# Per-feature-pair memsets between the embedding gathers on the GpSimd queue, with a scratch tensor for them

A Trainium2 kernel in raw Bass, reviewed for correctness before it was run.

## The reference

~~~python
import numpy as np
import jax
import jax.numpy as jnp
def _softmax(x, axis=-1):
    return jax.nn.softmax(x, axis=axis)
def _gelu(x):
    return jax.nn.gelu(x, approximate=True)
def _silu(x):
    return jax.nn.silu(x)
def _sigmoid(x):
    return jax.nn.sigmoid(x)
def _layernorm(x, axis=-1, eps=1e-05):
    m = jnp.mean(x, axis=axis, keepdims=True)
    v = jnp.var(x, axis=axis, keepdims=True)
    return (x - m) / jnp.sqrt(v + eps)
def _scatter_add(tgt, idx, src, axis=0):
    return tgt.at[idx].add(src)
def _segment_sum(src, seg, n):
    return jax.ops.segment_sum(src, seg, n)
kernel_name = 'mk_rec_standalone_d1_rec_r8_5958ae'
def setup_inputs(seed: int=0):
    np.random.seed(seed)
    _w = jnp.asarray
    def _rec_inputs():
        import jax
        import jax.numpy as jnp
        _rk = jax.random.key(seed)
        r_dense = -0.00338568 + 1.0005 * jax.random.normal(jax.random.fold_in(_rk, 1), (2048, 13), jnp.float32)
        r_sparse_idx = jnp.stack([jax.random.randint(jax.random.fold_in(jax.random.fold_in(_rk, 2), 0), (2048,), 2, 12500, jnp.int32), jax.random.randint(jax.random.fold_in(jax.random.fold_in(_rk, 2), 1), (2048,), 1, 99999, jnp.int32), jax.random.randint(jax.random.fold_in(jax.random.fold_in(_rk, 2), 2), (2048,), 0, 12500, jnp.int32), jax.random.randint(jax.random.fold_in(jax.random.fold_in(_rk, 2), 3), (2048,), 5, 12500, jnp.int32), jax.random.randint(jax.random.fold_in(jax.random.fold_in(_rk, 2), 4), (2048,), 20, 99993, jnp.int32), jax.random.randint(jax.random.fold_in(jax.random.fold_in(_rk, 2), 5), (2048,), 0, 99993, jnp.int32), jax.random.randint(jax.random.fold_in(jax.random.fold_in(_rk, 2), 6), (2048,), 2, 99999, jnp.int32), jax.random.randint(jax.random.fold_in(jax.random.fold_in(_rk, 2), 7), (2048,), 2, 99995, jnp.int32), jax.random.randint(jax.random.fold_in(jax.random.fold_in(_rk, 2), 8), (2048,), 0, 99999, jnp.int32), jax.random.randint(jax.random.fold_in(jax.random.fold_in(_rk, 2), 9), (2048,), 2, 99986, jnp.int32), jax.random.randint(jax.random.fold_in(jax.random.fold_in(_rk, 2), 10), (2048,), 4, 99999, jnp.int32), jax.random.randint(jax.random.fold_in(jax.random.fold_in(_rk, 2), 11), (2048,), 15, 99999, jnp.int32), jax.random.randint(jax.random.fold_in(jax.random.fold_in(_rk, 2), 12), (2048,), 0, 99989, jnp.int32), jax.random.randint(jax.random.fold_in(jax.random.fold_in(_rk, 2), 13), (2048,), 5, 99990, jnp.int32), jax.random.randint(jax.random.fold_in(jax.random.fold_in(_rk, 2), 14), (2048,), 2, 99996, jnp.int32), jax.random.randint(jax.random.fold_in(jax.random.fold_in(_rk, 2), 15), (2048,), 3, 99994, jnp.int32), jax.random.randint(jax.random.fold_in(jax.random.fold_in(_rk, 2), 16), (2048,), 0, 99998, jnp.int32), jax.random.randint(jax.random.fold_in(jax.random.fold_in(_rk, 2), 17), (2048,), 13, 99998, jnp.int32), jax.random.randint(jax.random.fold_in(jax.random.fold_in(_rk, 2), 18), (2048,), 10, 12498, jnp.int32), jax.random.randint(jax.random.fold_in(jax.random.fold_in(_rk, 2), 19), (2048,), 0, 99999, jnp.int32), jax.random.randint(jax.random.fold_in(jax.random.fold_in(_rk, 2), 20), (2048,), 0, 99995, jnp.int32), jax.random.randint(jax.random.fold_in(jax.random.fold_in(_rk, 2), 21), (2048,), 1, 99998, jnp.int32), jax.random.randint(jax.random.fold_in(jax.random.fold_in(_rk, 2), 22), (2048,), 1, 99997, jnp.int32), jax.random.randint(jax.random.fold_in(jax.random.fold_in(_rk, 2), 23), (2048,), 2, 99989, jnp.int32), jax.random.randint(jax.random.fold_in(jax.random.fold_in(_rk, 2), 24), (2048,), 6, 12500, jnp.int32), jax.random.randint(jax.random.fold_in(jax.random.fold_in(_rk, 2), 25), (2048,), 2, 99995, jnp.int32)], axis=1)
        return (r_dense, r_sparse_idx)
    r_dense, r_sparse_idx = _rec_inputs()
    def _L0_rec_setup():
        import jax, jax.numpy as jnp
        import numpy as np
        B, NF, D, V, NDENSE = (2048, 26, 64, 12500, 13)
        key = jax.random.key(seed)
        ks = jax.random.split(key, 16)
        s = 0.05
        return {'dense': jax.random.normal(ks[0], (B, NDENSE), jnp.float32), 'sparse_idx': jax.random.randint(ks[1], (B, NF), 0, V), 'emb_tables': jax.random.normal(ks[2], (NF, V, D), jnp.float32) * s, 'dw1': jax.random.normal(ks[3], (NDENSE, D), jnp.float32) * s, 'db1': jnp.zeros((D,), jnp.float32), 'dw2': jax.random.normal(ks[4], (D, D), jnp.float32) * s, 'db2': jnp.zeros((D,), jnp.float32), 'ow1': jax.random.normal(ks[5], ((NF + 1) * D + NF * (NF + 1) // 2, 512), jnp.float32) * s, 'ob1': jnp.zeros((512,), jnp.float32), 'ow2': jax.random.normal(ks[6], (512, 256), jnp.float32) * s, 'ob2': jnp.zeros((256,), jnp.float32), 'ow3': jax.random.normal(ks[7], (256, 128), jnp.float32) * s, 'ob3': jnp.zeros((128,), jnp.float32), 'ow4': jax.random.normal(ks[8], (128, 1), jnp.float32) * s, 'ob4': jnp.zeros((1,), jnp.float32)}
    _L0_rec_all = _L0_rec_setup()
    _L0_rec_in = {k: v for k, v in _L0_rec_all.items() if k in ('emb_tables', 'dw1', 'db1', 'dw2', 'db2', 'ow1', 'ob1', 'ow2', 'ob2', 'ow3', 'ob3', 'ow4', 'ob4')}
    del _L0_rec_all
    return {'r_dense': r_dense, 'r_sparse_idx': r_sparse_idx, 'L0_rec_emb_tables': _L0_rec_in['emb_tables'], 'L0_rec_dw1': _L0_rec_in['dw1'], 'L0_rec_db1': _L0_rec_in['db1'], 'L0_rec_dw2': _L0_rec_in['dw2'], 'L0_rec_db2': _L0_rec_in['db2'], 'L0_rec_ow1': _L0_rec_in['ow1'], 'L0_rec_ob1': _L0_rec_in['ob1'], 'L0_rec_ow2': _L0_rec_in['ow2'], 'L0_rec_ob2': _L0_rec_in['ob2'], 'L0_rec_ow3': _L0_rec_in['ow3'], 'L0_rec_ob3': _L0_rec_in['ob3'], 'L0_rec_ow4': _L0_rec_in['ow4'], 'L0_rec_ob4': _L0_rec_in['ob4']}
def reference(r_dense, r_sparse_idx, L0_rec_emb_tables, L0_rec_dw1, L0_rec_db1, L0_rec_dw2, L0_rec_db2, L0_rec_ow1, L0_rec_ob1, L0_rec_ow2, L0_rec_ob2, L0_rec_ow3, L0_rec_ob3, L0_rec_ow4, L0_rec_ob4):
    import jax
    import jax.numpy as jnp
    def _L0_rec_ref(dense, sparse_idx, emb_tables, dw1, db1, dw2, db2, ow1, ob1, ow2, ob2, ow3, ob3, ow4, ob4):
        import jax, jax.numpy as jnp
        import numpy as np
        B, NF, D, V, NDENSE = (2048, 26, 64, 12500, 13)
        h = jax.nn.relu(dense @ dw1 + db1)
        dense_emb = jax.nn.relu(h @ dw2 + db2)
        f_ids = jnp.arange(emb_tables.shape[0])[None, :]
        sparse_emb = emb_tables[f_ids, sparse_idx]
        emb = jnp.concatenate([dense_emb[:, None, :], sparse_emb], axis=1)
        inter = jnp.einsum('bfd,bgd->bfg', emb, emb)
        iu0, iu1 = jnp.triu_indices(emb.shape[1], k=1)
        pairs = inter[:, iu0, iu1]
        z = jnp.concatenate([emb.reshape(emb.shape[0], -1), pairs], axis=1)
        z = jax.nn.relu(z @ ow1 + ob1)
        z = jax.nn.relu(z @ ow2 + ob2)
        z = jax.nn.relu(z @ ow3 + ob3)
        return z @ ow4 + ob4
    y = _L0_rec_ref(r_dense, r_sparse_idx, L0_rec_emb_tables, L0_rec_dw1, L0_rec_db1, L0_rec_dw2, L0_rec_db2, L0_rec_ow1, L0_rec_ob1, L0_rec_ow2, L0_rec_ob2, L0_rec_ow3, L0_rec_ob3, L0_rec_ow4, L0_rec_ob4)
    return y
_drawn_inputs = setup_inputs
def setup_inputs(seed=0):
    import zlib
    import numpy as np
    out = dict(_drawn_inputs(seed))
    spreads = {'L0_rec_db1': (0.0, 0.1),
     'L0_rec_db2': (0.0, 0.1),
     'L0_rec_ob1': (0.0, 0.1),
     'L0_rec_ob2': (0.0, 0.1),
     'L0_rec_ob3': (0.0, 0.1)}
    factors = {}
    for name, (base, spread) in spreads.items():
        noise = np.random.default_rng([zlib.crc32(name.encode()), seed]).standard_normal(out[name].shape)
        drawn = base * np.exp(spread * noise) if base else spread * noise
        out[name] = jnp.asarray(drawn.astype(out[name].dtype))
    for name, factor in factors.items():
        out[name] = (out[name] * factor).astype(out[name].dtype)
    return out
~~~

## The kernel before

This version passed the check below.

~~~python
from contextlib import ExitStack
import numpy as np
import concourse.bass as bass
from concourse import mybir
F32 = mybir.dt.float32
I32 = mybir.dt.int32
U32 = mybir.dt.uint32
ALU = mybir.AluOpType
ACT = mybir.ActivationFunctionType
P = 128
GROUPS = [(0, 4), (4, 8), (8, 12), (12, 13)]
BATCHES = [(0, 4), (4, 8), (8, 12), (12, 14), (14, 15), (15, 16)]
LAST = BATCHES[-1][0]
LAST_GROUPS = [(0, 4), (4, 8), (8, 10), (10, 12), (12, 13)]
def kernel_body(
    nc: bass.Bass,
    dense_t: bass.AP,
    idx: bass.AP,
    first: bass.AP,
    table: bass.AP,
    dw1: bass.AP,
    dw2: bass.AP,
    ow1: bass.AP,
    ow1_pairs: bass.AP,
    ow2: bass.AP,
    ow3: bass.AP,
    ow4: bass.AP,
    biases: bass.AP,
    ident: bass.AP,
    out: bass.AP,
    V: int,
):
    ND, B = dense_t.shape
    D = dw1.shape[1]
    H1, H2, H3 = ow1.shape[1], ow2.shape[1], ow3.shape[1]
    TILES = B // P
    NF = idx.shape[2]
    NP = NF // 2
    SLOTS = NF + 1
    NDELTA = (SLOTS - 1) // 2
    NPAIR = SLOTS * NDELTA
    QUAD = 32
    PC = 3
    PR = ow1_pairs.shape[0] // PC
    M1, M2 = H1 // P, H2 // P
    CHUNK = 512
    RING = 4
    NG = len(GROUPS)
    N = max(b - a for a, b in BATCHES) * P
    SETS = P // QUAD
    HALF = QUAD // 2
    GCOLS = SETS * SLOTS
    assert PR * PC >= NPAIR + 1 and PR <= P and 2 * D == P and H3 == P and H1 == CHUNK and GROUPS[-1][1] == NP
    assert TILES == BATCHES[-1][1] == 16
    with ExitStack() as ctx:
        def sb(name, shape, dt=F32):
            return ctx.enter_context(nc.sbuf_tensor(name, shape, dt))
        def psum(name, shape):
            return ctx.enter_context(nc.psum_tensor(name, shape, F32))
        def sem(name):
            return ctx.enter_context(nc.semaphore(name))
        tr_ps = psum("tr_ps", [P, 2, CHUNK])
        gram_ps = psum("gram_ps", [P, SETS, CHUNK])
        l1_ps = [psum(f"l1_ps{i}", [P, CHUNK]) for i in range(2)]
        first_sb = sb("first_sb", [P, 2, NF], I32)
        idx_raw = sb("idx_raw", [P, TILES, NF], I32)
        wrap = sb("wrap", [P, TILES, NF])
        idx_f = sb("idx_f", [P, TILES, NF])
        rows = sb("rows", [P, TILES, NF], U32)
        emb = sb("emb", [P, RING, NP, 2 * D])
        feat = [sb(f"feat{i}", [P, NP, P]) for i in range(2)]
        slots = [sb(f"slots{i}", [P, HALF, SETS, QUAD]) for i in range(2)]
        gram_c = sb("gram_c", [P, QUAD, SLOTS])
        gram_b = [sb(f"gram_b{i}", [P, SLOTS + NDELTA, QUAD]) for i in range(2)]
        pairs_b = [sb(f"pairs_b{i}", [P, PC * PR]) for i in range(2)]
        pairs = [sb(f"pairs{i}", [PR, PC, P]) for i in range(2)]
        dense_sb = sb("dense_sb", [ND, B])
        dense_h = sb("dense_h", [D, B])
        dense_e = sb("dense_e", [D, B])
        dw1_sb = sb("dw1_sb", [ND, D])
        dw2_sb = sb("dw2_sb", [D, D])
        w1_sb = sb("w1_sb", [P, NP, H1])
        w1d_sb = sb("w1d_sb", [D, H1])
        w1p_sb = sb("w1p_sb", [PR, PC, H1])
        w2_sb = sb("w2_sb", [P, M1, H2])
        w3_sb = sb("w3_sb", [P, M2, H3])
        w4_sb = sb("w4_sb", [P, 1])
        bias_sb = sb("bias_sb", [P, 6])
        ident_sb = sb("ident_sb", [P, P])
        h1 = [sb(f"h1_{i}", [P, H1]) for i in range(2)]
        h1t = [sb(f"h1t{i}", [P, M1, N]) for i in range(2)]
        h2 = sb("h2", [P, M2, N])
        h3 = sb("h3", [P, N])
        y = sb("y", [1, B])
        OB2, OB3, DB1, DB2, OB4 = 0, M2, M2 + 1, M2 + 2, M2 + 3
        first_in = sem("first_in")
        idx_in = sem("idx_in")
        dense_w_in = sem("dense_w_in")
        ident_in = sem("ident_in")
        w1_in = [sem(f"w1_in{n}") for n in range(NG)]
        w1d_in = sem("w1d_in")
        w1p_in = sem("w1p_in")
        w234_in = sem("w234_in")
        gathered = [[sem(f"gathered{r}_{n}") for n in range(NG)] for r in range(RING)]
        last_gathered = [sem(f"last_gathered{i}") for i in range(2)]
        out_stored = sem("out_stored")
        idx_step = sem("idx_step")
        rows_in = sem("rows_in")
        consts_in = sem("consts_in")
        dense1_done = sem("dense1_done")
        dense2_done = sem("dense2_done")
        dense_h_ready = sem("dense_h_ready")
        dense_e_ready = sem("dense_e_ready")
        transposed = sem("transposed")
        feat_act = sem("feat_act")
        feat_dve = sem("feat_dve")
        dense_slot = sem("dense_slot")
        slots_act = sem("slots_act")
        slots_dve = sem("slots_dve")
        gram_done = sem("gram_done")
        gram_copied = sem("gram_copied")
        gram_turned = sem("gram_turned")
        gram_ext = sem("gram_ext")
        pairs_picked = sem("pairs_picked")
        pairs_turned = sem("pairs_turned")
        pairs_in = sem("pairs_in")
        l1_done = sem("l1_done")
        h1_ready = sem("h1_ready")
        h1_turned = sem("h1_turned")
        h1t_ready = sem("h1t_ready")
        l2_done = sem("l2_done")
        l3_done = sem("l3_done")
        l4_done = sem("l4_done")
        upper_out = sem("upper_out")
        last_two = sem("last_two")
        last_moved = sem("last_moved")
        last_low = sem("last_low")
        last_high = sem("last_high")
        last_pairs_in = [sem(f"last_pairs_in{c}") for c in range(PC)]
        last_ext = sem("last_ext")
        last_l1 = sem("last_l1")
        last_h1 = sem("last_h1")
        last_l2 = sem("last_l2")
        last_h2 = [sem(f"last_h2_{k}") for k in range(M2)]
        last_l3 = sem("last_l3")
        last_h3 = sem("last_h3")
        last_l4 = sem("last_l4")
        last_y = sem("last_y")
        w1_dram = ow1[D:D + NP * P, :].rearrange("(k p) n -> p k n", p=P)
        block = ctx.enter_context(nc.Block())
        def end_stage(t):
            if 4 <= t < 12:
                return divmod(t - 4, 4)
            return {12: (2, 0), 13: (2, 2), 14: (3, 2)}.get(t)
        def mid_stages(t):
            return {13: [(2, 1)], 14: [(2, 3), (3, 0), (3, 1)]}.get(t, [])
        def groups(t):
            return LAST_GROUPS if t == LAST else GROUPS
        def out_count(stage):
            return 4 * stage[0] + stage[1] + 1
        def upper_ps(b, s):
            if b == 3 and s < 2:
                return gram_ps[:, 2 + s, :]
            if b == 4:
                return l1_ps[0][:] if s == 1 else gram_ps[:, 3, :]
            return tr_ps[:, 1, :]
        def last_ps(s):
            return l1_ps[0][:] if s == 1 else tr_ps[:, 0 if s == 2 else 1, :]
        def two_ps(h, part):
            return ((tr_ps[:, 1, :], gram_ps[:, 3, :]), (l1_ps[0][:], tr_ps[:, 0, :]))[h][part]
        def two_move(h, part, q):
            rows_q = slice(q * QUAD, (q + 1) * QUAD)
            n = HALF // 2
            src = two_ps(h, part)[rows_q, 0:n * 2 * SLOTS].rearrange("p (j c g) -> p j c g", c=2, g=SLOTS)[:, :, q - 2, :]
            dst = gram_ps[rows_q, h, part * n * QUAD:(part + 1) * n * QUAD].rearrange(
                "p (j g) -> p j g", g=QUAD)[:, :, 0:SLOTS]
            return dst, src
        def last_turned(c):
            return (tr_ps[0:PR, 0, 0:P], tr_ps[0:PR, 1, 0:P], l1_ps[0][0:PR, 0:P])[c]
        def upper_cols(b):
            return (BATCHES[b][1] - BATCHES[b][0]) * P
        @block.sync
        def _(sp):
            sp.dma_start(first_sb[:], first).then_inc(first_in, 16)
            sp.dma_start(ident_sb[:], ident).then_inc(ident_in, 16)
            sp.dma_start(w1d_sb[:], ow1[0:D, :]).then_inc(w1d_in, 16)
            for n, (a, b) in enumerate(GROUPS):
                sp.dma_start(w1_sb[:, a:b, :], w1_dram[:, a:b, :]).then_inc(w1_in[n], 16)
            sp.dma_start(w1p_sb[:], ow1_pairs.rearrange("(c r) n -> r c n", r=PR)).then_inc(w1p_in, 16)
            sp.dma_start(w2_sb[:], ow2.rearrange("(k p) n -> p k n", p=P)).then_inc(w234_in, 16)
            sp.dma_start(w3_sb[:], ow3.rearrange("(k p) n -> p k n", p=P)).then_inc(w234_in, 16)
            sp.dma_start(w4_sb[:], ow4).then_inc(w234_in, 16)
            for b, (a, e) in enumerate(BATCHES):
                if a == LAST:
                    sp.wait_ge(last_y, 1)
                else:
                    sp.wait_ge(upper_out, 4 * b + 4)
                sp.dma_start(out[a * P:e * P, :].rearrange("b o -> o b"), y[:, a * P:e * P]).then_inc(out_stored, 16)
            sp.wait_ge(out_stored, 16 * len(BATCHES))
        @block.gpsimd
        def _(pool):
            for t in range(TILES):
                pool.wait_ge(rows_in, min(t, 1) + 1)
                for n, (a, b) in enumerate(GROUPS):
                    if t >= 1:
                        pool.wait_ge(transposed, t * NG + (-2, 0, 1, 2)[n])
                    for c in range(2 * a, 2 * b):
                        pool.indirect_dma_start(
                            out=emb[:, t % RING, c // 2, c % 2 * D:(c % 2 + 1) * D], out_offset=None, in_=table,
                            in_offset=bass.IndirectOffsetOnAxis(ap=rows[:, t, c:c + 1], axis=0),
                        ).then_inc(last_gathered[(c // 2 - a) // 2] if t == LAST and n == 2 else gathered[t % RING][n], 16)
        @block.vector
        def _(dve):
            step = 0
            for a, b in ((0, 1), (1, TILES)):
                if a == 0:
                    dve.wait_ge(first_in, 16)
                    r = first_sb[:, 1:2, :]
                else:
                    dve.wait_ge(idx_in, 16)
                    r = idx_raw[:, a:b, :]
                w, f = wrap[:, a:b, :], idx_f[:, a:b, :]
                base = first_sb[:, 0:1, :].to_broadcast([P, b - a, NF])
                nc.vector.tensor_scalar(w, r, 0.0, float(V), ALU.is_lt, ALU.mult).then_inc(idx_step, 1)
                dve.wait_ge(idx_step, step + 1)
                nc.vector.scalar_tensor_tensor(out=f, in0=r, scalar=float(-V), in1=w,
                                               op0=ALU.max, op1=ALU.add).then_inc(idx_step, 1)
                dve.wait_ge(idx_step, step + 2)
                nc.vector.scalar_tensor_tensor(out=rows[:, a:b, :], in0=f, scalar=float(V - 1), in1=base,
                                               op0=ALU.min, op1=ALU.add).then_inc(rows_in, 1)
                step += 2
            for i in range(2):
                nc.vector.memset(slots[i][:, :, :, SLOTS:QUAD], 0.0).then_inc(consts_in, 1)
                nc.vector.memset(pairs_b[i][:, NPAIR:NPAIR + 1], 1.0).then_inc(consts_in, 1)
                nc.vector.memset(pairs_b[i][:, NPAIR + 1:PC * PR], 0.0).then_inc(consts_in, 1)
            dve.wait_ge(dense_w_in, 4 * 16)
            def evac_features(t, n):
                a, b = groups(t)[n]
                src = tr_ps[:, n % 2, 0:(b - a) * P].rearrange("p (k c) -> p k c", c=P)
                dve.wait_ge(transposed, t * NG + n + 1)
                nc.vector.tensor_copy(feat[t % 2][:, a:b, :], src).then_inc(feat_dve, 1)
            def group_slots(t, n):
                a, b = groups(t)[n]
                dve.wait_ge(transposed, t * NG + n + 1)
                for half, base in ((0, a), (1, NP + a)):
                    src = tr_ps[half * D:(half + 1) * D, n % 2, 0:(b - a) * P].rearrange(
                        "p (k c h j) -> p h j c k", k=b - a, h=2, j=HALF)
                    for h in range(2):
                        last = nc.vector.tensor_copy(slots[t % 2][h * D:(h + 1) * D, :, :, base:base + b - a], src[:, h])
                last.then_inc(slots_dve, 1)
            def pairs_copy(t):
                dve.wait_ge(pairs_turned, t + 1)
                nc.vector.tensor_copy(pairs[t % 2][:], tr_ps[0:PR, 0, 0:PC * P].rearrange(
                    "p (c b) -> p c b", b=P)).then_inc(pairs_in, 1)
            def hidden1_turn(t):
                dve.wait_ge(h1_turned, t + 1)
                b = sum(t >= e for _, e in BATCHES)
                c = (t - BATCHES[b][0]) * P
                nc.vector.tensor_copy(h1t[b % 2][:, :, c:c + P],
                                      l1_ps[t % 2][:].rearrange("p (m b) -> p m b", b=P)).then_inc(h1t_ready, 1)
            def gram_copies(t, half):
                dve.wait_ge(gram_done, 2 * t + half + 1)
                if half == 0 and t >= 1:
                    dve.wait_ge(gram_turned, t)
                for q in (2, 3):
                    rows_q = slice(q * QUAD, (q + 1) * QUAD)
                    src = gram_ps[rows_q, :, 0:SETS * GCOLS].rearrange(
                        "p (h k) (r c g) -> p h k r c g", h=2, r=SETS, c=SETS)[:, :, :, :, q, :]
                    dst = gram_c[rows_q].rearrange("p (h w k r) g -> p h w k r g", h=2, w=2, k=2)[:, :, half]
                    last = nc.vector.tensor_copy(dst, src)
                last.then_inc(gram_copied, 1)
            def turn_gram(t):
                dve.wait_ge(gram_copied, 4 * t + 4)
                if t >= 2:
                    dve.wait_ge(pairs_picked, t - 1)
                nc.vector.transpose(gram_b[t % 2][:, 0:SLOTS, :],
                                    gram_c[:].rearrange("p i g -> p g i")).then_inc(gram_turned, 1)
            def hidden2(b):
                n = upper_cols(b)
                dve.wait_ge(l2_done, 2 * b + 2)
                nc.vector.tensor_scalar(h2[:, 1, 0:n], upper_ps(b, 1)[:, 0:n], bias_sb[:, OB2 + 1:OB2 + 2], 0.0,
                                        ALU.add, ALU.max).then_inc(upper_out, 1)
            def last_group_slots(n):
                a, b = groups(LAST)[n]
                dve.wait_ge(transposed, LAST * NG + n + 1)
                src = tr_ps[0:D, n % 2, 0:(b - a) * P].rearrange("p (k c h j) -> p h j c k", k=b - a, h=2, j=HALF)
                for h in range(2):
                    last = nc.vector.tensor_copy(slots[LAST % 2][h * D:(h + 1) * D, :, :, a:b], src[:, h])
                last.then_inc(slots_dve, 1)
            def move_twos():
                for part in range(2):
                    dve.wait_ge(last_two, 2 * part + 2)
                    for h in range(2):
                        last = nc.vector.tensor_copy(*two_move(h, part, 3))
                last.then_inc(last_moved, 1)
            def turn_last_gram():
                dve.wait_ge(gram_done, 2 * LAST + 1)
                dve.wait_ge(last_moved, 2)
                src = gram_ps[:, 0:2, :].rearrange("p k (j g) -> p g (k j)", g=QUAD)[:, 0:SLOTS, :]
                nc.vector.transpose(gram_b[LAST % 2][:, 0:SLOTS, :], src).then_inc(gram_turned, 1)
            def pick_high_pairs():
                g = gram_b[LAST % 2]
                dve.wait_ge(gram_turned, LAST + 1)
                nc.vector.tensor_copy(g[:, SLOTS:SLOTS + NDELTA, SLOTS - NDELTA:SLOTS],
                                      g[:, 0:NDELTA, SLOTS - NDELTA:SLOTS]).then_inc(last_ext, 1)
                dve.wait_ge(last_ext, 1)
                flat = g[:].rearrange("p g f -> p (g f)")
                n = NDELTA + 1
                src = bass.AP(tensor=flat.tensor, offset=flat.offset + QUAD + n * (QUAD + 1),
                              ap=[flat.ap[0], [QUAD + 1, SLOTS - n], [QUAD, NDELTA]])
                nc.vector.tensor_copy(pairs_b[LAST % 2][:, n * NDELTA:NPAIR].rearrange("p (s d) -> p s d", d=NDELTA),
                                      src).then_inc(last_high, 1)
            def last_pairs_copy(c):
                dve.wait_ge(pairs_turned, LAST + 1 + c)
                nc.vector.tensor_copy(pairs[LAST % 2][:, c, :], last_turned(c)).then_inc(last_pairs_in[c], 1)
            def last_hidden2():
                dve.wait_ge(last_l2, 2)
                nc.vector.tensor_scalar(h2[:, 1, 0:P], last_ps(1)[:, 0:P], bias_sb[:, OB2 + 1:OB2 + 2], 0.0,
                                        ALU.add, ALU.max).then_inc(last_h2[1], 1)
            for t in range(LAST):
                if t >= 1:
                    gram_copies(t - 1, 0)
                    if end_stage(t - 1) and end_stage(t - 1)[1] == 1:
                        hidden2(end_stage(t - 1)[0])
                    gram_copies(t - 1, 1)
                    turn_gram(t - 1)
                    pairs_copy(t - 1)
                evac_features(t, 1)
                group_slots(t, 1)
                if t >= 1:
                    hidden1_turn(t - 1)
                for b, s in mid_stages(t):
                    if s == 1:
                        hidden2(b)
                evac_features(t, 3)
                group_slots(t, 3)
            gram_copies(14, 0)
            gram_copies(14, 1)
            turn_gram(14)
            pairs_copy(14)
            evac_features(15, 1)
            group_slots(15, 1)
            hidden1_turn(14)
            hidden2(4)
            evac_features(15, 3)
            group_slots(15, 3)
            last_group_slots(4)
            dve.wait_ge(slots_act, 2 * LAST + 3)
            evac_features(15, 4)
            move_twos()
            turn_last_gram()
            pick_high_pairs()
            last_pairs_copy(0)
            last_pairs_copy(2)
            last_hidden2()
        @block.scalar
        def _(act):
            act.dma_start(idx_raw[:], idx).then_inc(idx_in, 16)
            act.dma_start(bias_sb[:], biases).then_inc(dense_w_in, 16)
            act.dma_start(dense_sb[:], dense_t).then_inc(dense_w_in, 16)
            act.dma_start(dw1_sb[:], dw1).then_inc(dense_w_in, 16)
            act.dma_start(dw2_sb[:], dw2).then_inc(dense_w_in, 16)
            act.wait_ge(dense_w_in, 4 * 16)
            for c in range(B // CHUNK):
                cols = slice(c * CHUNK, (c + 1) * CHUNK)
                act.wait_ge(dense1_done, c + 1)
                nc.scalar.activation(dense_h[:, cols], gram_ps[0:D, c, :], ACT.Relu,
                                     bias=bias_sb[0:D, DB1:DB1 + 1]).then_inc(dense_h_ready, 1)
            for c in range(B // CHUNK):
                cols = slice(c * CHUNK, (c + 1) * CHUNK)
                act.wait_ge(dense2_done, c + 1)
                nc.scalar.activation(dense_e[:, cols], gram_ps[0:D, c, :], ACT.Relu,
                                     bias=bias_sb[0:D, DB2:DB2 + 1]).then_inc(dense_e_ready, 1)
            act.wait_ge(dense_e_ready, B // CHUNK)
            def evac_features(t, n):
                a, b = groups(t)[n]
                src = tr_ps[:, n % 2, 0:(b - a) * P].rearrange("p (k c) -> p k c", c=P)
                act.wait_ge(transposed, t * NG + n + 1)
                nc.scalar.copy(feat[t % 2][:, a:b, :], src).then_inc(feat_act, 1)
            def group_slots(t, n):
                a, b = groups(t)[n]
                for half, base in ((0, a), (1, NP + a)):
                    src = tr_ps[half * D:(half + 1) * D, n % 2, 0:(b - a) * P].rearrange(
                        "p (k c h j) -> p h j c k", k=b - a, h=2, j=HALF)
                    for h in range(2):
                        last = nc.scalar.copy(slots[t % 2][h * D:(h + 1) * D, :, :, base:base + b - a], src[:, h])
                last.then_inc(slots_act, 1)
            def gram_copies(t, half):
                act.wait_ge(gram_done, 2 * t + half + 1)
                if half == 0 and t >= 1:
                    act.wait_ge(gram_turned, t)
                for q in (0, 1):
                    rows_q = slice(q * QUAD, (q + 1) * QUAD)
                    src = gram_ps[rows_q, :, 0:SETS * GCOLS].rearrange(
                        "p (h k) (r c g) -> p h k r c g", h=2, r=SETS, c=SETS)[:, :, :, :, q, :]
                    dst = gram_c[rows_q].rearrange("p (h w k r) g -> p h w k r g", h=2, w=2, k=2)[:, :, half]
                    last = nc.scalar.copy(dst, src)
                last.then_inc(gram_copied, 1)
            def pick_pairs(t):
                act.wait_ge(gram_turned, t + 1)
                g = gram_b[t % 2]
                nc.scalar.copy(g[:, SLOTS:SLOTS + NDELTA, SLOTS - NDELTA:SLOTS],
                               g[:, 0:NDELTA, SLOTS - NDELTA:SLOTS]).then_inc(gram_ext, 1)
                act.wait_ge(gram_ext, t + 1)
                flat = g[:].rearrange("p g f -> p (g f)")
                src = bass.AP(tensor=flat.tensor, offset=flat.offset + QUAD,
                              ap=[flat.ap[0], [QUAD + 1, SLOTS], [QUAD, NDELTA]])
                nc.scalar.copy(pairs_b[t % 2][:, 0:NPAIR].rearrange("p (s d) -> p s d", d=NDELTA), src).then_inc(
                    pairs_picked, 1)
            def hidden1(t):
                act.wait_ge(l1_done, t + 1)
                nc.scalar.activation(h1[t % 2][:], l1_ps[t % 2][:], ACT.Relu).then_inc(h1_ready, 1)
            def hidden2(b):
                n = upper_cols(b)
                act.wait_ge(l2_done, 2 * b + 1)
                nc.scalar.activation(h2[:, 0, 0:n], upper_ps(b, 0)[:, 0:n], ACT.Relu,
                                     bias=bias_sb[:, OB2:OB2 + 1]).then_inc(upper_out, 1)
            def hidden3(b):
                n = upper_cols(b)
                act.wait_ge(l3_done, b + 1)
                nc.scalar.activation(h3[:, 0:n], upper_ps(b, 2)[:, 0:n], ACT.Relu,
                                     bias=bias_sb[:, OB3:OB3 + 1]).then_inc(upper_out, 1)
            def result(b):
                n, c = upper_cols(b), BATCHES[b][0] * P
                act.wait_ge(l4_done, b + 1)
                nc.scalar.activation(y[0:1, c:c + n], upper_ps(b, 3)[0:1, 0:n], ACT.Identity,
                                     bias=bias_sb[0:1, OB4:OB4 + 1]).then_inc(upper_out, 1)
            def dense_slots(t):
                src = dense_e[:, t * P:(t + 1) * P].rearrange("p (c h j) -> p h j c", h=2, j=HALF)
                for h in range(2):
                    last = nc.scalar.copy(slots[t % 2][h * D:(h + 1) * D, :, :, NF], src[:, h])
                last.then_inc(dense_slot, 1)
            def upper_act(b, s):
                if s == 0:
                    hidden2(b)
                elif s == 2:
                    hidden3(b)
                elif s == 3:
                    result(b)
            def last_group_slots(n):
                a, b = groups(LAST)[n]
                act.wait_ge(transposed, LAST * NG + n + 1)
                src = tr_ps[D:2 * D, n % 2, 0:(b - a) * P].rearrange("p (k c h j) -> p h j c k", k=b - a, h=2, j=HALF)
                for h in range(2):
                    last = nc.scalar.copy(slots[LAST % 2][h * D:(h + 1) * D, :, :, NP + a:NP + b], src[:, h])
                last.then_inc(slots_act, 1)
            def move_twos():
                for part in range(2):
                    act.wait_ge(last_two, 2 * part + 2)
                    for h in range(2):
                        last = nc.scalar.copy(*two_move(h, part, 2))
                last.then_inc(last_moved, 1)
            def pick_low_pairs():
                act.wait_ge(gram_turned, LAST + 1)
                flat = gram_b[LAST % 2][:].rearrange("p g f -> p (g f)")
                n = NDELTA + 1
                src = bass.AP(tensor=flat.tensor, offset=flat.offset + QUAD,
                              ap=[flat.ap[0], [QUAD + 1, n], [QUAD, NDELTA]])
                nc.scalar.copy(pairs_b[LAST % 2][:, 0:n * NDELTA].rearrange("p (s d) -> p s d", d=NDELTA),
                               src).then_inc(last_low, 1)
            def last_pairs_copy(c):
                act.wait_ge(pairs_turned, LAST + 1 + c)
                nc.scalar.copy(pairs[LAST % 2][:, c, :], last_turned(c)).then_inc(last_pairs_in[c], 1)
            def last_hidden1(part):
                m = slice(2 * part, 2 * part + 2)
                act.wait_ge(last_l1, part + 1)
                src = (l1_ps[LAST % 2][:, 0:2 * P], gram_ps[:, 2, 0:2 * P])[part].rearrange("p (m b) -> p m b", b=P)
                nc.scalar.activation(h1t[1][:, m, 0:P], src, ACT.Relu).then_inc(last_h1, 1)
            def last_hidden2():
                act.wait_ge(last_l2, 1)
                nc.scalar.activation(h2[:, 0, 0:P], last_ps(0)[:, 0:P], ACT.Relu,
                                     bias=bias_sb[:, OB2:OB2 + 1]).then_inc(last_h2[0], 1)
            def last_hidden3():
                act.wait_ge(last_l3, 1)
                nc.scalar.activation(h3[:, 0:P], last_ps(2)[:, 0:P], ACT.Relu,
                                     bias=bias_sb[:, OB3:OB3 + 1]).then_inc(last_h3, 1)
            def last_result():
                act.wait_ge(last_l4, 1)
                nc.scalar.activation(y[0:1, LAST * P:B], last_ps(3)[0:1, 0:P], ACT.Identity,
                                     bias=bias_sb[0:1, OB4:OB4 + 1]).then_inc(last_y, 1)
            for t in range(LAST):
                if t >= 1:
                    gram_copies(t - 1, 0)
                    if end_stage(t - 1):
                        upper_act(*end_stage(t - 1))
                evac_features(t, 0)
                group_slots(t, 0)
                if t >= 1:
                    gram_copies(t - 1, 1)
                    pick_pairs(t - 1)
                    hidden1(t - 1)
                dense_slots(t)
                for stage in mid_stages(t):
                    upper_act(*stage)
                evac_features(t, 2)
                group_slots(t, 2)
            gram_copies(14, 0)
            hidden3(3)
            gram_copies(14, 1)
            result(3)
            evac_features(15, 0)
            group_slots(15, 0)
            pick_pairs(14)
            hidden1(14)
            dense_slots(15)
            hidden2(4)
            evac_features(15, 2)
            group_slots(15, 2)
            hidden3(4)
            result(4)
            last_group_slots(4)
            move_twos()
            pick_low_pairs()
            last_pairs_copy(1)
            last_hidden1(0)
            last_hidden1(1)
            last_hidden2()
            last_hidden3()
            last_result()
        @block.tensor
        def _(pe):
            pe.wait_ge(dense_w_in, 4 * 16)
            for c in range(B // CHUNK):
                nc.tensor.matmul(gram_ps[0:D, c, :], dw1_sb[:], dense_sb[:, c * CHUNK:(c + 1) * CHUNK],
                                 start=True, stop=True).then_inc(dense1_done, 1)
            for c in range(B // CHUNK):
                pe.wait_ge(dense_h_ready, c + 1)
                nc.tensor.matmul(gram_ps[0:D, c, :], dw2_sb[:], dense_h[:, c * CHUNK:(c + 1) * CHUNK],
                                 start=True, stop=True).then_inc(dense2_done, 1)
            pe.wait_ge(ident_in, 16)
            pe.wait_ge(consts_in, 6)
            pe.wait_ge(dense_e_ready, B // CHUNK)
            def transposes(t, n):
                a, b = GROUPS[n]
                if n >= 2:
                    pe.wait_ge((slots_act, slots_dve)[n % 2], 2 * t + 1)
                if n == 1 and t >= 1 and end_stage(t - 1):
                    pe.wait_ge(upper_out, out_count(end_stage(t - 1)))
                if n == 2 and t >= 1:
                    pe.wait_ge(pairs_in, t)
                if n == 3 and mid_stages(t):
                    pe.wait_ge(upper_out, out_count(mid_stages(t)[0]))
                pe.wait_ge(gathered[t % RING][n], (t // RING + 1) * 32 * (b - a))
                for k in range(a, b):
                    last = nc.tensor.transpose(tr_ps[:, n % 2, (k - a) * P:(k - a + 1) * P], emb[:, t % RING, k, :],
                                               ident_sb[:])
                last.then_inc(transposed, 1)
            def last_transposes(n):
                a, b = LAST_GROUPS[n]
                if n in (2, 3):
                    pe.wait_ge(last_gathered[n - 2], 32 * (b - a))
                else:
                    pe.wait_ge(gathered[LAST % RING][3], (LAST // RING + 1) * 32)
                for k in range(a, b):
                    last = nc.tensor.transpose(tr_ps[:, n % 2, (k - a) * P:(k - a + 1) * P], emb[:, LAST % RING, k, :],
                                               ident_sb[:])
                last.then_inc(transposed, 1)
            def turn_pairs(t, evacuated):
                pe.wait_ge(slots_act, evacuated)
                pe.wait_ge(pairs_picked, t + 1)
                for c in range(PC):
                    mm = nc.tensor.transpose(tr_ps[0:PR, 0, c * P:(c + 1) * P],
                                             pairs_b[t % 2][:, c * PR:(c + 1) * PR], ident_sb[:])
                mm.then_inc(pairs_turned, 1)
            def gram(t, half):
                if half == 0:
                    pe.wait_ge(dense_slot, t + 1)
                    pe.wait_ge(slots_act, 2 * t + 2)
                    pe.wait_ge(slots_dve, 2 * t + 2)
                    if t == 14:
                        pe.wait_ge(upper_out, out_count((3, 1)))
                if 2 * t + half > 0:
                    pe.wait_ge(gram_copied, 4 * t + 2 * half)
                for j in range(half * HALF // 2, (half + 1) * HALF // 2):
                    for h in range(2):
                        x = slots[t % 2][h * D:(h + 1) * D, j]
                        bank, r = 2 * h + j // SETS % 2, j % SETS
                        mm = nc.tensor.matmul(gram_ps[:, bank, r * GCOLS:(r + 1) * GCOLS],
                                              x.rearrange("p c f -> p (c f)"), x[:, :, 0:SLOTS],
                                              start=True, stop=True)
                mm.then_inc(gram_done, 1)
            def features1(t, a, b):
                for n in range(a, b):
                    if n == 0:
                        if t == 0:
                            pe.wait_ge(w1d_in, 16)
                        if t >= 2:
                            pe.wait_ge(h1t_ready, t - 1)
                        nc.tensor.matmul(l1_ps[t % 2][:], dense_e[:, t * P:(t + 1) * P], w1d_sb[:],
                                         start=True, stop=False)
                    else:
                        if n in (1, 9):
                            pe.wait_ge(feat_act, 2 * t + 1 + n // 9)
                        if n in (5, 13):
                            pe.wait_ge(feat_dve, 2 * t + 1 + n // 13)
                        if t == 0 and n % 4 == 1:
                            pe.wait_ge(w1_in[n // 4], 16)
                        nc.tensor.matmul(l1_ps[t % 2][:], feat[t % 2][:, n - 1, :], w1_sb[:, n - 1, :],
                                         start=False, stop=False)
            def pairs1(t):
                if t == 0:
                    pe.wait_ge(w1p_in, 16)
                pe.wait_ge(pairs_in, t + 1)
                for c in range(PC):
                    mm = nc.tensor.matmul(l1_ps[t % 2][:], pairs[t % 2][:, c, :], w1p_sb[:, c, :],
                                          start=False, stop=c == PC - 1)
                mm.then_inc(l1_done, 1)
            def turn_hidden1(t):
                pe.wait_ge(h1_ready, t + 1)
                for m in range(M1):
                    mm = nc.tensor.transpose(l1_ps[t % 2][:, m * P:(m + 1) * P], h1[t % 2][:, m * P:(m + 1) * P],
                                             ident_sb[:])
                mm.then_inc(h1_turned, 1)
            def upper(b, s, evacuated):
                n = upper_cols(b)
                pe.wait_ge(slots_dve, evacuated)
                if b + s > 0 and (b, s) not in ((3, 1), (4, 1)):
                    pe.wait_ge(upper_out, 4 * b + s)
                if (b, s) == (3, 0):
                    pe.wait_ge(gram_copied, 4 * 13 + 4)
                if s == 0:
                    pe.wait_ge(h1t_ready, BATCHES[b][1])
                    if b == 0:
                        pe.wait_ge(w234_in, 48)
                if s in (0, 1):
                    for k in range(M1):
                        mm = nc.tensor.matmul(upper_ps(b, s)[:, 0:n], w2_sb[:, k, s * P:(s + 1) * P], h1t[b % 2][:, k, 0:n],
                                              start=(k == 0), stop=(k == M1 - 1))
                    mm.then_inc(l2_done, 1)
                elif s == 2:
                    for k in range(M2):
                        mm = nc.tensor.matmul(upper_ps(b, s)[:, 0:n], w3_sb[:, k, :], h2[:, k, 0:n],
                                              start=(k == 0), stop=(k == M2 - 1))
                    mm.then_inc(l3_done, 1)
                else:
                    nc.tensor.matmul(upper_ps(b, s)[0:1, 0:n], w4_sb[:], h3[:, 0:n], start=True, stop=True).then_inc(l4_done, 1)
            def last_gram():
                pe.wait_ge(slots_act, 2 * LAST + 3)
                pe.wait_ge(slots_dve, 2 * LAST + 3)
                n = HALF // 2
                for part in range(2):
                    if part == 0:
                        pe.wait_ge(feat_dve, 2 * LAST + 2)
                    else:
                        pe.wait_ge(feat_dve, 2 * LAST + 3)
                        pe.wait_ge(upper_out, out_count((4, 3)))
                    for j in range(n):
                        for h in range(2):
                            x = slots[LAST % 2][h * D:(h + 1) * D, part * n + j, 2:4]
                            mm = nc.tensor.matmul(two_ps(h, part)[2 * QUAD:P, j * 2 * SLOTS:(j + 1) * 2 * SLOTS],
                                                  x.rearrange("p c f -> p (c f)"), x[:, :, 0:SLOTS],
                                                  start=True, stop=True)
                            if j == n - 1:
                                mm.then_inc(last_two, 1)
                for j in range(HALF):
                    for c in range(2):
                        for h in range(2):
                            x = slots[LAST % 2][h * D:(h + 1) * D, j, c]
                            mm = nc.tensor.matmul(gram_ps[c * QUAD:(c + 1) * QUAD, h, j * QUAD:j * QUAD + SLOTS],
                                                  x, x[:, 0:SLOTS], start=True, stop=True)
                mm.then_inc(gram_done, 1)
            def turn_last_pairs():
                pe.wait_ge(feat_dve, 2 * LAST + 3)
                pe.wait_ge(last_low, 1)
                for c in range(PC):
                    if c == 1:
                        pe.wait_ge(last_high, 1)
                    nc.tensor.transpose(last_turned(c), pairs_b[LAST % 2][:, c * PR:(c + 1) * PR],
                                        ident_sb[:]).then_inc(pairs_turned, 1)
            def last_l1_ps(m):
                return (l1_ps[LAST % 2][:], gram_ps[:, 2, :])[m // 2][:, m % 2 * P:(m % 2 + 1) * P]
            def last_features1(a, b, parts=range(M1)):
                for n in range(a, b):
                    if n == 0:
                        pe.wait_ge(h1t_ready, LAST - 1)
                        pe.wait_ge(gram_copied, 4 * LAST)
                        w, x = w1d_sb[:], dense_e[:, LAST * P:B]
                    else:
                        if n in (1, 9):
                            pe.wait_ge(feat_act, 2 * LAST + 1 + n // 9)
                        if n in (5, 11, 13):
                            pe.wait_ge(feat_dve, 2 * LAST + 1 + n // 11 + n // 13)
                        w, x = w1_sb[:, n - 1, :], feat[LAST % 2][:, n - 1, :]
                    for m in parts:
                        nc.tensor.matmul(last_l1_ps(m), w[:, m * P:(m + 1) * P], x,
                                         start=(n == 0 and m % 2 == 0), stop=False)
            def last_pairs1():
                for c in range(PC):
                    pe.wait_ge(last_pairs_in[c], 1)
                    for m in range(M1):
                        mm = nc.tensor.matmul(last_l1_ps(m), w1p_sb[:, c, m * P:(m + 1) * P],
                                              pairs[LAST % 2][:, c, :], start=False, stop=c == PC - 1 and m % 2 == 1)
                        if c == PC - 1 and m % 2 == 1:
                            mm.then_inc(last_l1, 1)
            def last_layer2():
                for part in range(2):
                    pe.wait_ge(last_h1, part + 1)
                    for s in range(M2):
                        for k in (2 * part, 2 * part + 1):
                            mm = nc.tensor.matmul(last_ps(s)[:, 0:P], w2_sb[:, k, s * P:(s + 1) * P],
                                                  h1t[1][:, k, 0:P], start=(k == 0), stop=(k == M1 - 1))
                        if part == 1:
                            mm.then_inc(last_l2, 1)
            def last_layer3():
                for k in range(M2):
                    pe.wait_ge(last_h2[k], 1)
                    mm = nc.tensor.matmul(last_ps(2)[:, 0:P], w3_sb[:, k, :], h2[:, k, 0:P],
                                          start=(k == 0), stop=(k == M2 - 1))
                mm.then_inc(last_l3, 1)
            def last_layer4():
                pe.wait_ge(last_h3, 1)
                nc.tensor.matmul(last_ps(3)[0:1, 0:P], w4_sb[:], h3[:, 0:P], start=True, stop=True).then_inc(last_l4, 1)
            for t in range(LAST):
                transposes(t, 0)
                if t >= 1:
                    gram(t - 1, 1)
                features1(t, 0, 5)
                if t >= 1:
                    turn_pairs(t - 1, 2 * t + 1)
                    pairs1(t - 1)
                transposes(t, 1)
                if t >= 1:
                    turn_hidden1(t - 1)
                features1(t, 5, 9)
                for stage in mid_stages(t):
                    upper(*stage, 2 * t + 1)
                transposes(t, 2)
                transposes(t, 3)
                features1(t, 9, 14)
                gram(t, 0)
                if end_stage(t):
                    upper(*end_stage(t), 2 * t + 2)
            gram(14, 1)
            upper(3, 3, 30)
            transposes(15, 0)
            last_features1(0, 5)
            turn_pairs(14, 31)
            pairs1(14)
            pe.wait_ge(upper_out, 16)
            transposes(15, 1)
            turn_hidden1(14)
            last_features1(5, 9)
            upper(4, 0, 31)
            upper(4, 1, 31)
            pe.wait_ge(pairs_in, 15)
            last_transposes(2)
            last_features1(9, 11)
            pe.wait_ge(dense_slot, LAST + 1)
            pe.wait_ge(slots_act, 2 * LAST + 2)
            last_transposes(3)
            upper(4, 2, 31)
            last_features1(11, 12)
            upper(4, 3, 31)
            last_transposes(4)
            last_features1(12, 13, (0, 1))
            last_gram()
            last_features1(12, 13, (2, 3))
            last_features1(13, 14)
            turn_last_pairs()
            last_pairs1()
            last_layer2()
            last_layer3()
            last_layer4()
def pair_rows(slots, deltas, emb_of_slot):
    n = len(emb_of_slot)
    number = {}
    for f in range(n):
        for g in range(f + 1, n):
            number[f, g] = len(number)
    order = []
    for s in range(slots):
        for d in range(1, deltas + 1):
            f, g = emb_of_slot[s], emb_of_slot[(s + d) % slots]
            order.append(number[min(f, g), max(f, g)])
    return order
def kernel(**inputs):
    import numpy as _np
    import concourse.bacc as _bacc
    from concourse import mybir as _mybir
    from concourse.bass_utils import run_bass_kernel_spmd as _run
    x = {k.removeprefix("L0_rec_"): _np.asarray(v) for k, v in inputs.items()}
    NF, V, D = x["emb_tables"].shape
    B = x["r_dense"].shape[0]
    NP, SLOTS = NF // 2, NF + 1
    tiles = B // P
    idx = x["r_sparse_idx"].reshape(tiles, P, NF).transpose(1, 0, 2)
    emb_of_slot = [2 * k + 1 for k in range(NP)] + [2 * k + 2 for k in range(NP)] + [0]
    ow1_pairs = _np.zeros((3 * 118, x["ow1"].shape[1]), _np.float32)
    ow1_pairs[0:351] = x["ow1"][SLOTS * D:][_np.array(pair_rows(SLOTS, NF // 2, emb_of_slot))]
    ow1_pairs[351] = x["ob1"]
    biases = _np.zeros((P, 6), _np.float32)
    biases[:, 0:2] = x["ob2"].reshape(2, P).T
    biases[:, 2] = x["ob3"]
    biases[0:D, 3] = x["db1"]
    biases[0:D, 4] = x["db2"]
    biases[0, 5] = x["ob4"][0]
    base = _np.tile(_np.arange(NF, dtype=_np.int32) * V, (P, 1))
    arrays = {
        "dense_t_dram": x["r_dense"].T,
        "idx_dram": idx,
        "first_dram": _np.stack([base, idx[:, 0]], axis=1),
        "table_dram": x["emb_tables"].reshape(NF * V, D),
        "dw1_dram": x["dw1"],
        "dw2_dram": x["dw2"],
        "ow1_dram": x["ow1"],
        "ow1_pairs_dram": ow1_pairs,
        "ow2_dram": x["ow2"],
        "ow3_dram": x["ow3"],
        "ow4_dram": x["ow4"],
        "biases_dram": biases,
        "ident_dram": _np.eye(P, dtype=_np.float32),
    }
    arrays = {k: _np.ascontiguousarray(v) for k, v in arrays.items()}
    nc = _bacc.Bacc("TRN2", target_bir_lowering=False, num_devices=1)
    args = [nc.dram_tensor(k, a.shape, _mybir.dt.from_np(a.dtype), kind="ExternalInput").ap()
            for k, a in arrays.items()]
    args.append(nc.dram_tensor("out_dram", (B, 1), F32, kind="ExternalOutput").ap())
    kernel_body(nc, *args, V)
    r = _run(nc, [arrays], core_ids=[0])
    return r.results[0]["out_dram"]
~~~

## The change

The kernel runs a DLRM-style ranking model: embedding gathers, pairwise dot products and a four-layer MLP, with hand-written semaphores across the five engines. The change puts a one-column Pool memset after every second indirect gather, so that the GpSimd queue issues its 416 gathers with a small, regular gap after each completed feature pair. Each memset writes its own column of a new scratch tensor `pace`. No existing wait, increment or operand is meant to change.

~~~diff
--- before.py
+++ after.py
@@ -67,8 +67,9 @@
         wrap = sb("wrap", [P, TILES, NF])
         idx_f = sb("idx_f", [P, TILES, NF])
         rows = sb("rows", [P, TILES, NF], U32)
         emb = sb("emb", [P, RING, NP, 2 * D])
+        pace = sb("pace", [P, TILES, NP])
         feat = [sb(f"feat{i}", [P, NP, P]) for i in range(2)]
         slots = [sb(f"slots{i}", [P, HALF, SETS, QUAD]) for i in range(2)]
         gram_c = sb("gram_c", [P, QUAD, SLOTS])
         gram_b = [sb(f"gram_b{i}", [P, SLOTS + NDELTA, QUAD]) for i in range(2)]
@@ -208,8 +209,10 @@
                         pool.indirect_dma_start(
                             out=emb[:, t % RING, c // 2, c % 2 * D:(c % 2 + 1) * D], out_offset=None, in_=table,
                             in_offset=bass.IndirectOffsetOnAxis(ap=rows[:, t, c:c + 1], axis=0),
                         ).then_inc(last_gathered[(c // 2 - a) // 2] if t == LAST and n == 2 else gathered[t % RING][n], 16)
+                        if c % 2:
+                            nc.gpsimd.memset(pace[:, t, c // 2:c // 2 + 1], 0.0)
         @block.vector
         def _(dve):
             step = 0
             for a, b in ((0, 1), (1, TILES)):
~~~

## The check

The check is the build for the chip, then a run in the instruction-level simulator with its race detector on. The run must end, and the outputs must be finite and agree with the reference within bounds. The ways it can end:

A. it passes
B. a data race: two accesses to the same memory (SBUF, PSUM or DRAM) that nothing orders, a PSUM bank conflict among them
C. a semaphore race: a wait that different increments can meet, or an increment or clear that is not ordered with a wait and can change what the wait sees
D. deadlock or hang: instructions wait on each other for ever, whether the build finds the cycle, the simulator stops, or the run times out
E. NaN or inf turns up in an output or on the way
F. wrong values: finite, but they differ from the reference by more than the check allows
G. a read of memory that was never written or still holds another tile's data, or an access out of bounds
H. the build refuses the kernel: no space, an operand or instruction that the hardware rules do not allow, or a check of the builder such as low-precision accumulation
I. the chip stops the program with an error

## The review, before the run

**The new writes.** `pace` is `[P, TILES, NP]`, and the only code that names it is `nc.gpsimd.memset(pace[:, t, c // 2:c // 2 + 1], 0.0)`. The guard `if c % 2` runs it once per pair, for c = 1, 3, ..., 25. `c // 2` therefore takes 0..12 against a size of 13, and t takes 0..15 against 16. All 208 writes are in bounds and go to 208 different columns. With no second write to a column and no reader, there is no WAW, RAW or WAR pair to order. The missing `then_inc` is harmless because nothing has to wait for the memset.

The Trainium skill's GPSIMD Engine Reference warns that one Q7 core may start the next Pool instruction while another is still writing. That matters only to a Pool instruction that reads the earlier output. The gathers read `rows` and `table`, never `pace`.

**SBUF space.** In bytes per partition:
- Index tensors 6,864; `emb` 26,624; `feat` 13,312; `slots` 16,384.
- `gram_c` 3,456; `gram_b` 10,240; `pairs_b` and `pairs` 5,904.
- Dense tensors 24,576, with 512 for their weights; `w1_sb` 26,624; other weights, biases and identity 13,852.
- `h1` 4,096; `h1t` 16,384; `h2` and `h3` 6,144; `y` 8,192.

These sum to 183,164. `pace` adds 16·13·4 = 832, giving 183,996. The Trainium skill's SBUF page leaves about 208 KiB (212,992 bytes) usable on trn2, so it fits with room for padding. PSUM is untouched: 2 + 4 + 2 = 8 banks.

**Operand legality.** The output is an fp32 `[128, 1]` SBUF slice starting at partition 0. The kernel already builds a memset of that shape on `pairs_b[i][:, NPAIR:NPAIR + 1]`. GpSimd does not touch PSUM here.

**Semaphore counts.** The `.then_inc(...)` stays on the indirect DMA and the memset increments nothing. Group n still adds 32·(b−a) per tile to `gathered[t % RING][n]`, matching `(t // RING + 1) * 32 * (b - a)`. For the last tile, group 2 still splits into `last_gathered[0]` (pairs 8, 9) and `last_gathered[1]` (pairs 10, 11), 64 each, matching `32 * (b - a)` for the two-pair groups.

**Ring reuse.** Tile t+4 overwrites tile t's slot in `emb`. The gate `pool.wait_ge(transposed, t * NG + (-2, 0, 1, 2)[n])` is still ahead of each group's first gather. For t = 4, n = 0 it waits for 14, while tile 0's group 0 transpose finished at count 1. Memsets following these gathers cannot move them ahead of the wait.

**Deadlock.** The memsets wait on nothing, so no edge is added to the wait graph. The largest Pool wait is 62, met after `transposes(15, 1)`, whose own gathers are issued earlier in the Pool queue. Sharing an SBUF port with VectorE delays work but creates no cycle.

**Changed timing.** Later gathers would matter only if some ordering rested on speed.
- The shared counter `gram_copied` cannot run ahead on one engine, since `gram(t, 1)` waits for `4 * t + 2` before enabling the second half.
- `upper_out` may receive stages 0 and 1 of batches 3 and 4 in either order, but the waits are 14 and 18, which need both.
- `upper(4, 2, 31)` follows `last_transposes(3)` before group 3 is evacuated, but writes `gram_ps[:, 3, :]`, not `tr_ps`.
- `upper(4, 1)` reuses `l1_ps[0]` after `h1t_ready` reaches 15.

**Numerics and initialisation.** The output dataflow is identical. `pace` is written and never read.

The place that deserves least trust is the shifted timing against the hand-written PSUM reuse in the last tile; the reuses checked there are ordered by semaphores.

Chances: A 94%, B 2%, C 1%, D 1%, E 0.3%, F 0.4%, G 0.3%, H 0.7%, I 0.3%.

Forecast: A.

## The result

The version passed the check. It also gave the right result on a Trainium2 chip.

## An earlier try

An earlier version of this change failed with a data race:

~~~text
RaceCondition: Single-core race (core 0)
WRITE(pace) without proper synchronization with prior op WRITE(pace) which is Pool instruction #6, but this WRITE is only synchronized with Pool instructions through #4.
Prior Instruction I-82 :  PL Memset out=[dt.float32@pace_set:[[1, 128], [1, 1]]] mode=Const constant=0 
Current Instruction I-86 :  PL Memset out=[dt.float32@pace_set:[[1, 128], [1, 1]]] mode=Const constant=0 
~~~

From that version to this one:

~~~diff
--- before.py
+++ after.py
@@ -68,7 +68,7 @@
         idx_f = sb("idx_f", [P, TILES, NF])
         rows = sb("rows", [P, TILES, NF], U32)
         emb = sb("emb", [P, RING, NP, 2 * D])
-        pace = sb("pace", [P, 1])
+        pace = sb("pace", [P, TILES, NP])
         feat = [sb(f"feat{i}", [P, NP, P]) for i in range(2)]
         slots = [sb(f"slots{i}", [P, HALF, SETS, QUAD]) for i in range(2)]
         gram_c = sb("gram_c", [P, QUAD, SLOTS])
@@ -210,7 +210,8 @@
                             out=emb[:, t % RING, c // 2, c % 2 * D:(c % 2 + 1) * D], out_offset=None, in_=table,
                             in_offset=bass.IndirectOffsetOnAxis(ap=rows[:, t, c:c + 1], axis=0),
                         ).then_inc(last_gathered[(c // 2 - a) // 2] if t == LAST and n == 2 else gathered[t % RING][n], 16)
-                        nc.gpsimd.memset(pace[:], 0.0)
+                        if c % 2:
+                            nc.gpsimd.memset(pace[:, t, c // 2:c // 2 + 1], 0.0)
         @block.vector
         def _(dve):
             step = 0
~~~

## Which parts matter

Each of these was run through the same check:

- the change without its part at lines 212 to 212 (from `@block.vector`) of the kernel before: passed the check

## Why

The added instruction is safe because no two of its writes touch the same bytes and nothing reads them. `pace` is `[P, TILES, NP]`, and the only use is `nc.gpsimd.memset(pace[:, t, c // 2:c // 2 + 1], 0.0)` under `if c % 2:`. Over one tile c runs 0..25, so the guard admits 13 odd values and `c // 2` takes 0..12 once each. Over 16 tiles that is 208 writes to 208 columns, all in bounds.

The earlier try shows what the separate columns are for. There `pace` was `[P, 1]` and a memset followed every gather, so 16 × 26 = 416 writes fell on one column. The detector stopped on "WRITE(pace) without proper synchronization with prior op WRITE(pace)", and both instructions named are Pool memsets. Program order on one engine therefore did not satisfy it. The memsets carried no `.then_inc`, and the `.then_inc` beside them belongs to the gather, so no increment signalled a memset's completion.

Three things changed between that try and this one: the shape of `pace`, the slice that the memset writes, and the guard. No run separates them. From the code, the guard alone would still leave 208 writes on one column. The wider tensor indexed by `c // 2` but without the guard would have c = 0 and c = 1 write the same column. Either slip leaves repeated writes to the same bytes with no increment on the memsets, so the detector would probably refuse both; neither was run.

The remaining risk was disturbing the gathers, and the code keeps them as they were:
- Ring reuse in `emb` is still held by `pool.wait_ge(transposed, t * NG + (-2, 0, 1, 2)[n])`, ahead of each group's first gather. At t = 4, n = 0 it asks for 14, past tile 0's group 0 at count 1.
- Semaphore totals are unchanged. Each gather still adds 16, so a group of b−a pairs adds 32·(b−a), matching `(t // RING + 1) * 32 * (b - a)`. A memset adds nothing.
- No cycle appears, since the memset waits for nothing. The largest Pool wait, 62, is met by `transposes(15, 1)`, whose own gathers are issued earlier in the Pool queue.
- Space is ample: 183,164 bytes per partition before, 832 more now, against the roughly 208 KiB that the Trainium skill's SBUF page gives as usable.

The run without the lines added before `@block.vector` drops the memsets, leaves only the declaration, and also passes. So the memsets are not needed for correctness, and the larger allocation does no harm.

Some things stay open. The message says the later write was synchronised "only ... through #4", and the printed text does not show how that count arises. No timing is shown either, so whether the memsets pace the gathers, or help speed, is unknown.

## On a chip

This version also gave the right result on a Trainium2 chip, so nothing about its values is left open for that run. No timing is shown. The Trainium skill's SBUF page says GpSimd shares an SBUF port pair with VectorE under an exclusive lock, so the real gap between gathers may vary with VectorE's work, and a simulator pass alone does not settle it.

## The review in hindsight

The forecast was right, and the deciding step was the count of columns: "With no second write to a column and no reader, there is no WAW, RAW or WAR pair to order." That is exactly the property the earlier try lacked. The counts of gather increments and Pool waits also hold against the code.

One sentence, a fair reading of the skill page's warning about stale reads, was too narrow for the race detector. Of unordered Pool instructions, the review says "That matters only to a Pool instruction that reads the earlier output." The earlier try was refused for two Pool writes to the same bytes with no reader at all. The conclusion survives because write-after-write had already been closed in the sentences before, but that remark taken alone would have let the `[P, 1]` version through. The review read the guard and the index `c // 2` together, though it did not spell out that without the guard two memsets share each column.

## What to carry to other kernels

When an instruction is added only for its effect on timing, its output still has to be ordered or kept disjoint: the race detector here refused two memsets on the same engine that wrote the same scratch bytes, though nothing read them. Count distinct destinations over every loop trip, and check the index together with any guard that thins the trips. Then confirm that the existing `.then_inc` stays on the instruction whose completion the waits mean.
